# A change to a kernel

A Trainium2 kernel in raw Bass. Each change is traced through the code before it is run; then its result is given, and at the end why.

## The inputs

From the reference program:

~~~python
kernel_name = 'mk_decoder_postln_d1_seqx_r8_6ca796'
~~~

The reference program's inputs, by name, type and shape:

~~~text
x: float32 [32, 128, 128]
ctx_1024: float32 [32, 128, 128]
mask_BxS2_bf0: bool [32, 128]
L0_attn_wq: float32 [128, 128]
L0_attn_wk: float32 [128, 128]
L0_attn_wv: float32 [128, 128]
L0_attn_wo: float32 [128, 128]
L0_xattn_Wq: float32 [128, 128]
L0_xattn_bq: float32 [128]
L0_xattn_Wk: float32 [128, 128]
L0_xattn_bk: float32 [128]
L0_xattn_Wv: float32 [128, 128]
L0_xattn_bv: float32 [128]
L0_ffn_Wr: float32 [8, 128]
L0_ffn_br: float32 [8]
L0_ffn_W1: float32 [8, 512, 128]
L0_ffn_b1: float32 [8, 512]
L0_ffn_W2: float32 [8, 128, 512]
L0_ffn_b2: float32 [8, 128]
L0_ffn_gamma: float32 [128]
L0_ffn_beta: float32 [128]
~~~

## The kernel

This version passes the check below. Parts that the changes do not touch are left out, as marked.

~~~python
from contextlib import ExitStack
import concourse.bass as bass
from concourse import mybir
def decoder_layer(nc, x, ctx_1024, mask, wq, wk, wv, wo, Wq, bq, Wk, bk, Wv, bv,
                  Wr, br, W1, b1, W2, b2, gamma, beta, out):
    F32, BF16, F16 = mybir.dt.float32, mybir.dt.bfloat16, mybir.dt.float16
    U8, U32, I32 = mybir.dt.uint8, mybir.dt.uint32, mybir.dt.int32
    ALU, ACT, AX = mybir.AluOpType, mybir.ActivationFunctionType, mybir.AxisListType
    B, P, D = x.shape
    H, HD = 16, D // 16
    E, F = W1.shape[0], W1.shape[1]
    FC = F // P
    TB = 4
    T = B // TB
    NT = TB * P
    HS = 64
    HR = P // HS
    HG = H // HR
    X_SCALE = 8.0
    HP = 10
    NEG = -1e30
    ROUND = 1.5 * 2.0 ** 23
    A_STEPS, B_STEPS, C_STEPS = 84, 80, 96
    CREDIT = 16
    ctx = ExitStack()
    with ctx:
        def sb(name, shape, dt=F32):
            return ctx.enter_context(nc.sbuf_tensor(name, shape, dt))
        counters = []
        def sem(name):
            s = ctx.enter_context(nc.semaphore(name))
            counters.append(s)
            return s
        def after(eng, s, n):
            eng.wait_ge(s, n + CREDIT)
        def after_dma(eng, s, n):
            eng.wait_ge(s, 16 * (n + CREDIT))
        class Chain:
            def __init__(self, eng, s):
                self.eng, self.s, self.n, self.turn = eng, s, 0, 0
            def __call__(self, instruction):
                instruction.then_inc(self.s, 1)
                self.n += 1
            def settle(self):
                self.eng.wait_ge(self.s, self.n + self.turn)
        X = sb("X", [P, B, D])
        Y = sb("Y", [P, B, D])
# ... lines 48 to 55 left out
        W_T = sb("W_T", [P, 3, D])
# ... lines 57 to 75 left out
        b2_parts = sb("b2_parts", [3 * E, 3, D], BF16)
        ident = sb("ident", [P, P])
        ident16 = sb("ident16", [P, P], BF16)
        ones = sb("ones", [P, P])
# ... lines 80 to 88 left out
        PS = ctx.enter_context(nc.psum_tensor("PS", [P, 8, 512], F32))
        x_sq = ctx.enter_context(nc.semaphore("x_sq"))
        x_ms = ctx.enter_context(nc.semaphore("x_ms"))
        x_rms = ctx.enter_context(nc.semaphore("x_rms"))
        x_scaled = ctx.enter_context(nc.semaphore("x_scaled"))
        w1_in = ctx.enter_context(nc.semaphore("w1_in"))
        w_int_ready = ctx.enter_context(nc.semaphore("w_int_ready"))
        w_ready = ctx.enter_context(nc.semaphore("w_ready"))
        w_scaled = ctx.enter_context(nc.semaphore("w_scaled"))
        w_top_ready = ctx.enter_context(nc.semaphore("w_top_ready"))
        small_psum = ctx.enter_context(nc.semaphore("small_psum"))
        small_ready = ctx.enter_context(nc.semaphore("small_ready"))
        wT_psum = ctx.enter_context(nc.semaphore("wT_psum"))
        w_high = ctx.enter_context(nc.semaphore("w_high"))
        x0_in = ctx.enter_context(nc.semaphore("x0_in"))
        x_in = ctx.enter_context(nc.semaphore("x_in"))
        w_in = ctx.enter_context(nc.semaphore("w_in"))
        xw_in = ctx.enter_context(nc.semaphore("xw_in"))
        ffn_in = ctx.enter_context(nc.semaphore("ffn_in"))
        out_done = ctx.enter_context(nc.semaphore("out_done"))
        consts = ctx.enter_context(nc.semaphore("consts"))
        prep_pe = ctx.enter_context(nc.semaphore("prep_pe"))
        prep_dve = ctx.enter_context(nc.semaphore("prep_dve"))
        prep_act = ctx.enter_context(nc.semaphore("prep_act"))
        prep_pool = ctx.enter_context(nc.semaphore("prep_pool"))
        w_abs_ready = ctx.enter_context(nc.semaphore("w_abs_ready"))
        w_split = ctx.enter_context(nc.semaphore("w_split"))
        b1_psum = ctx.enter_context(nc.semaphore("b1_psum"))
        dve_chain = ctx.enter_context(nc.semaphore("dve_chain"))
        act_chain = ctx.enter_context(nc.semaphore("act_chain"))
        pool_chain = ctx.enter_context(nc.semaphore("pool_chain"))
        ssq1 = sb("ssq1", [P, B])
        amax1 = sb("amax1", [P, B])
        rms1 = sb("rms1", [P, B])
        clip1 = sb("clip1", [P, B])
        rec1 = sb("rec1", [P, B])
        s1 = sb("s1", [P, B])
        inv1 = sb("inv1", [P, B])
        inv1sq = sb("inv1sq", [P, B])
        w_qk = sb("w_qk", [P, 1])
        c_qk = sb("c_qk", [P, B])
        c_v = sb("c_v", [P, B])
        xq_f = sb("xq_f", [P, TB, D])
        xq = sb("xq", [P, TB, D], BF16)
        xqT = sb("xqT", [P, TB, P], BF16)
        qkv = sb("qkv", [P, 4, 3 * D])
        QK = sb("QK", [P, 4, 2, H, HS], BF16)
        QKT = sb("QKT", [P, 8, HG, P], BF16)
        prod1 = QK[:].rearrange("p a b c d -> p (a b c d)").bitcast(F32).rearrange("p (a b) -> p a b", a=2)
        prod2 = QKT[:].rearrange("p a b c -> p (a b c)").bitcast(F32).rearrange("p (a b) -> p a b", a=2)
        S1 = sb("S1", [P, H * H])
        S1m = sb("S1m", [P, 2, H])
        S1d = sb("S1d", [P, 2, H * H])
        E1 = sb("E1", [P, 2, H * H])
        E1sum = sb("E1sum", [P, 2, H])
        E1inv = sb("E1inv", [P, 4, H])
        hctx = sb("hctx", [P, 2, D])
        ysq = sb("ysq", [P, TB, D])
        ssq2 = sb("ssq2", [P, TB])
        ms2 = sb("ms2", [P, TB])
        amax2 = sb("amax2", [P, TB])
        rms2 = sb("rms2", [P, TB])
        clip2 = sb("clip2", [P, TB])
        rec2 = sb("rec2", [P, TB])
        s2 = sb("s2", [P, TB])
        f2 = sb("f2", [P, TB])
        yq_f = sb("yq_f", [P, TB, D])
        yq = sb("yq", [P, TB, D], BF16)
        yqT = sb("yqT", [P, TB, P], BF16)
        z1 = sb("z1", [P, TB, D])
        bn1 = sb("bn1", [P, TB, 6])
        mv1 = sb("mv1", [P, TB, 2])
        ve1 = sb("ve1", [P, TB])
        rstd1 = sb("rstd1", [P, TB])
        shuffle = nc.dram_tensor("shuffle", [B, H, P, HD], F32, kind="Internal").ap()
        xq_ready = sem("xq_ready")
        xqT_psum = sem("xqT_psum")
        xqT_ready = sem("xqT_ready")
        qkv_psum = sem("qkv_psum")
        qkv_ready = sem("qkv_ready")
        qk_prod = sem("qk_prod")
        s1_ready = sem("s1_ready")
        e1_ready = sem("e1_ready")
        av_prod = sem("av_prod")
        qk_share = sem("qk_share")
        av_share = sem("av_share")
        s_psum = sem("s_psum")
        hctx_psum = sem("hctx_psum")
        hctx_ready = sem("hctx_ready")
        shuffled = sem("shuffled")
        y_in = sem("y_in")
        ysq_ready = sem("ysq_ready")
        ms2_ready = sem("ms2_ready")
        rms2_ready = sem("rms2_ready")
        yq_ready = sem("yq_ready")
        yqT_psum = sem("yqT_psum")
        yqT_ready = sem("yqT_ready")
        wo_psum = sem("wo_psum")
        z1_ready = sem("z1_ready")
        ve1_ready = sem("ve1_ready")
        rstd1_ready = sem("rstd1_ready")
        x1_ready = sem("x1_ready")
        x1s = sb("x1s", [P, TB, D])
# ... lines 192 to 197 left out
        HO = 8 * (HD + 1)
        VF = 8 * (HO + HD + 1)
# ... lines 200 to 206 left out
        PT = W1_raw[:].rearrange("p (a h) q -> p a h q", a=2)
# ... lines 208 to 298 left out
        stored = sem("stored")
        def bc(ap, n):
            return ap.unsqueeze(2).broadcast_to((ap.shape[0], ap.shape[1], n))
        def batch(t, i):
            return bass.ds(TB * t + i, 1)
        def tile(t):
            return bass.ds(TB * t, TB)
# ... lines 306 to 321 left out
        def slots(j, side, first, end, by=1):
            return QK[:, j, side, :, 0:6 * HD].rearrange("p h (s d) -> p h s d", d=HD)[:, :, first:end:by, :]
        def heads(ap):
            return ap.rearrange("p (h d) -> p h d", h=H)
        def banks(a):
            return PS[:, 2 * a:2 * a + 2, :]
        def half_heads(ap, a):
            pat = "p (g r) q -> p r g q" if len(ap.shape) == 3 else "p (g r) -> p r g"
            return ap[:, 8 * a:8 * a + 8].rearrange(pat, r=HR)
        def qk_products(eng, i, first, end):
            n = end - first
            q = qkv[:, i, 0:D].rearrange("p (d h a) -> p d h a", a=1, d=HD)[:, :, first:end, :]
            k = qkv[:, i, D:2 * D].rearrange("p (d a t) -> p d a t", a=1, t=H)
            return eng.tensor_tensor(prod1[:, i % 2, :].rearrange("p (d h t) -> p d h t", d=HD, h=H)[:, :, first:end, :],
                                     q.broadcast_to((P, HD, n, H)), k.broadcast_to((P, HD, n, H)), ALU.mult)
        def av_products(eng, i, first, end):
            n = end - first
            a = E1[:, i % 2, H * first:H * end].rearrange("p (h t a) -> p t h a", a=1, t=H)
            v = qkv[:, i, 2 * D:].rearrange("p (t a d) -> p t a d", a=1, t=H)
            return eng.tensor_tensor(prod2[:, i % 2, :].rearrange("p (t h d) -> p t h d", t=H, h=H)[:, :, first:end, :],
                                     a.broadcast_to((P, H, n, HD)), v.broadcast_to((P, H, n, HD)), ALU.mult)
        expert_slots = {(0, 3): ((), (0,)), (1, 0): ((1,), (2,)), (1, 1): ((3,), (4,)), (1, 2): ((5,), (6,)),
                        (1, 3): ((7,), ())}
        W_BANKS = (5, 4)
        def experts_at(u, j, end):
            return expert_slots.get((u, j), ((), ()))[end] if isinstance(u, int) else ()
        def diagonal(b):
            return v_frame[:, b].rearrange("p a (n c) -> p a n c", n=8)[:, :, :, 0:HD + 1]
        NC = E * FC
        def prepared(g):
            return (1, g + 2) if g + 2 < E else (0, g + 2 - E)
        block = ctx.enter_context(nc.Block())
        def bcast_dma(eng, dst, src, s):
            eng.dma_start(dst, src.rearrange("(a n) -> a n", a=1).broadcast_to((P, src.shape[0]))).then_inc(s, 16)
# ... lines 356 to 399 left out
        def _(pool):
# ... lines 401 to 421 left out
            ch.settle()
            pool.tensor_tensor(sel[:], bc(diag[:, 0, :], P), sel[:], ALU.mult).then_inc(consts, 1)
            pool.memset(xa[:, :, D - 1], 1.0).then_inc(consts, 1)
            pool.wait_ge(x_ms, 1)
            pool.tensor_tensor(rms1[:, 0:TB], ssq1[:, 0:TB], half[:, 0:TB], ALU.pow).then_inc(x_rms, 1)
            def a_turn(u, parity, there):
                first = isinstance(u, int) and u == 0
                for j in range(TB):
                    k = TB * u + j
                    l, i = divmod(j - 1, TB)
                    if there(-l):
                        after(pool, qkv_ready, k)
                        after(pool, s1_ready, k - 2)
                        qk_products(pool, i, 0, HP).then_inc(qk_prod, 1)
                    l, i = divmod(j - 2, TB)
                    if there(-l):
                        after(pool, e1_ready, k - 1)
                        after(pool, hctx_ready, k - 3)
                        av_products(pool, i, 0, HP).then_inc(av_prod, 1)
                    if first and j == 2:
                        pool.wait_ge(x_ms, 2)
# ... lines 443 to 466 left out
            def b_turn(u, parity, there):
# ... lines 468 to 471 left out
                for j in range(TB):
                    k = TB * u + j
                    if there(0):
                        after(pool, split_ready, k)
                        after(pool, high_ready, k + 1)
                        for side in range(2):
                            ch(pool.tensor_tensor(heads(qk_rest[:, side]), heads(qk_f[:, j % 2, side]),
                                                  slots(j, side, 4, 5)[:, :, 0, :], ALU.subtract))
                        ch.settle()
                        pool.tensor_tensor(QK[:, j, 1, :, 6 * HD], ones[:, 0:H],
# ... lines 482 to 487 left out
                        for side, low in enumerate((5, 2)):
                            last = pool.tensor_tensor(slots(j, side, low, low + 1)[:, :, 0, :], heads(qk_rest[:, side]),
                                                      slots(j, side, 1, 2)[:, :, 0, :], ALU.subtract)
                            if side == 0:
                                ch(last)
# ... lines 493 to 497 left out
            def c_turn(u, parity, there):
                for n in range(NC):
                    if n % FC == 2:
                        split_tile, e = prepared(n // FC)
                        if there(split_tile):
# ... lines 503 to 508 left out
                            pool.tensor_tensor(x_lo[:, e % 4, :], xe[:, e % 2, :], x_hi[:, e % 4, :],
                                               ALU.subtract).then_inc(xsplit_ready, 1)
                    if n == 7 and there(2):
                        after(pool, ve3_ready, u - 1)
# ... lines 513 to 519 left out
        def _(pe):
            pe.wait_ge(consts, 7)
            pe.wait_ge(prep_dve, 1)
            pe.matmul(PS[:, 0, 0:4], ones[:], w_abs[:], start=True, stop=True).then_inc(prep_pe, 1)
            pe.transpose(PS[:, 1, 0:B], mask_f[:], ident[0:B, 0:B]).then_inc(prep_pe, 1)
            pe.wait_ge(w_int_ready, 1)
            for n in range(4):
# ... lines 527 to 529 left out
            def expert(g):
                if g >= 1:
                    pe.wait_ge(w_split, g)
                for n in range(4):
                    pe.transpose(PS[:, W_BANKS[0], n * P:(n + 1) * P], W1_raw[:, 4 * g + n, :], ident[:])
                    last = pe.transpose(PS[:, W_BANKS[1], n * P:(n + 1) * P],
                                        W2_raw[:, g, n * P:(n + 1) * P], ident[:])
                last.then_inc(wT_psum, 1)
            def a_turn(u, parity, there):
                for j in range(TB):
# ... lines 540 to 543 left out
                    if there(-l):
                        after(pe, av_prod, k - 2)
                        after(pe, av_share, k - 2)
                        after(pe, hctx_ready, k - 3)
                        for t in range(H):
                            last = pe.matmul(PS[:, 6, 0:D], ident[:], prod2[:, i % 2, D * t:D * (t + 1)],
                                             start=(t == 0), stop=(t == H - 1))
                        last.then_inc(hctx_psum, 1)
                    if j == 0 and there(0):
                        after(pe, xq_ready, u + 1)
                        after(pe, xqT_ready, u)
                        for i in range(TB):
                            last = pe.transpose(PS[:, 0, i * 64:i * 64 + 64].bitcast(BF16), xq[:, i, :], ident16[:])
                        last.then_inc(xqT_psum, 1)
                        after(pe, xqT_ready, u + 1)
                    if there(0):
                        after(pe, qkv_ready, k - 1)
                        pe.matmul(PS[:, 1 + j % 2, 0:3 * D], xqT[:, j, :],
                                  w_intT[:, 0:3, :].rearrange("p a d -> p (a d)"),
                                  start=True, stop=True).then_inc(qkv_psum, 1)
                    if j == 0 and there(2):
                        after(pe, yq_ready, u - 1)
                        after(pe, yqT_ready, u - 2)
                        for i in range(TB):
                            last = pe.transpose(PS[:, 3, i * 64:i * 64 + 64].bitcast(BF16), yq[:, i, :], ident16[:])
                        last.then_inc(yqT_psum, 1)
                    if j == 1 and there(2):
                        after(pe, yqT_ready, u - 1)
                        after(pe, z1_ready, u - 2)
                        for i in range(TB):
                            last = pe.matmul(PS[:, 4, i * D:(i + 1) * D], yqT[:, i, :], w_intT[:, 3, :],
                                             start=True, stop=True)
                        last.then_inc(wo_psum, 1)
                    l, i = divmod(j - 1, TB)
                    if there(-l) and i % 2 == 0:
                        after(pe, qk_prod, k)
                        after(pe, qk_share, k)
                        after(pe, s1_ready, k - 2)
                        for d in range(HD):
                            last = pe.matmul(PS[:, 7, 0:H * H], ident[:], prod1[:, 0, H * H * d:H * H * (d + 1)],
                                             start=(d == 0), stop=(d == HD - 1))
                        last.then_inc(s_psum, 1)
                    if isinstance(u, int) and u == 0:
                        if j == 0:
                            pe.wait_ge(w1_in, 16 * 4)
                            pe.transpose(PS[:, 3, 0:E * FC], b1_rows[:], ident[0:E * FC, 0:E * FC]).then_inc(b1_psum, 1)
                        if j == 2:
                            pe.wait_ge(w_ready, 1)
                            pe.transpose(PS[:, 3, 64:64 + E], Wr_raw[:], ident[0:E, 0:E])
                            pe.wait_ge(xw_in, 16 * 8)
                            for n in range(3):
                                last = pe.transpose(PS[:, 3, (n + 1) * D:(n + 2) * D], W_raw[:, n, :], ident[:])
                            last.then_inc(small_psum, 1)
                            pe.wait_ge(ffn_in, 16 * 4)
                    for g in experts_at(u, j, 1):
                        expert(g)
            turns(pe, 2, a_turn)
            after(pe, z1_ready, T)
            after(pe, qkv_ready, B)
            def b_turn(u, parity, there):
                if there(0):
                    after(pe, x1s_ready, u + 1)
                    after(pe, qT_ready, TB * u - 1)
                    for i in range(TB):
                        last = pe.transpose(PS[:, 4, i * P:(i + 1) * P], x1s[:, i, :], ident[:])
                    last.then_inc(x1T_psum, 1)
                    after_dma(pe, ctx_in, u + 1)
                    after(pe, kT_ready, TB * u - 1)
                    for i in range(TB):
                        last = pe.transpose(PS[:, 5, i * P:(i + 1) * P], cs[:, i, :], ident[:])
                    last.then_inc(cT_psum, 1)
                def spread(bank, j, side, ready):
                    for g in range(HG):
                        last = pe.transpose(PS[:, bank, g * 64:(g + 1) * 64].bitcast(BF16),
                                            QK[:, j, side, HR * g:HR * g + HR, :].rearrange("p h r -> p (h r)"),
                                            ident16[:])
                    last.then_inc(ready, 1)
                def half_scores(a, left, right, used, ready):
                    for g in range(HG // 2):
                        for r in range(HR):
                            rows = slice(HS * r, HS * r + used)
                            last = pe.matmul(PS[:, 2 * a + r, g * P:(g + 1) * P], left[rows, HG // 2 * a + g, :],
                                             right[rows, HG // 2 * a + g, :], start=True, stop=True)
                    last.then_inc(ready, 1)
                for j in range(TB):
# ... lines 629 to 645 left out
                    if there(-((j - 6) // TB)):
                        after(pe, outT_ready, k - 5)
                        for a in range(2):
                            last = pe.transpose(PS[:, 7, a * HO:(a + 1) * HO], outT[:, a * P:(a + 1) * P],
                                                ident[0:HO, 0:HO])
                        last.then_inc(out_psum, 1)
                    l, i = divmod(j - 3, TB)
                    if there(-l):
                        after(pe, m_ready, k - 2)
                        after(pe, qT_ready, k - 1 if there(-((j - 2) // TB)) else B)
                        after(pe, qmT_ready, k - 3)
                        spread(4, i, 0, qmT_psum)
# ... lines 658 to 662 left out
                    def half_outputs(a):
                        l, i = divmod(j - 5, TB)
                        if there(-l):
                            after(pe, p_ready, 2 * (k - 5) + a + 1)
                            after(pe, att_ready, k - 5)
                            after(pe, v_ready, k - 4)
                            for n in range(8):
                                last = pe.matmul(PS[0:HO, 7, a * P:(a + 1) * P], v_frame[:, i % 2, a, HO * n:HO * (n + 1)],
                                                 PT[:, i % 2, 8 * a + n, :], start=(n == 0), stop=(n == 7))
                            if a == 1:
                                last.then_inc(pv_psum, 1)
                    def half_shifted(a):
                        l, i = divmod(j - 4, TB)
                        if there(-l):
                            after(pe, qmT_ready, k - 3)
                            after(pe, max_done, 2 * (k - 2) + a + 1 if there(-((j - 2) // TB)) else 2 * B)
                            after(pe, p_ready, 2 * (k - 5) + a + 1)
                            half_scores(a, KT[:, i], QmT[:, i % 2], 6 * HD + 4, scoreT_psum)
# ... lines 681 to 690 left out
            def c_turn(u, parity, there):
                def down(n, lag):
                    i = NC * (u - lag) + n
                    after(pe, h_lo_ready, i + 1)
                    o = PS[:, 4 + (parity - lag) % 2, :]
                    pe.matmul(o, W2_hi[:, n, :], h_hi[:, n % 4, :], start=False, stop=False)
                    pe.matmul(o, W2_hi[:, n, :], h_lo[:, n % 4, :], start=False, stop=False)
                    pe.matmul(o, W2_lo[:, n, :], h_hi[:, n % 4, :], start=False,
                              stop=(n == NC - 1)).then_inc(down_done, 1)
                for n in range(NC):
# ... lines 701 to 729 left out
                    if n == 4 and there(2):
                        after(pe, oT_ready, u - 1)
                        after(pe, rwT_ready, u if there(1) else T)
                        for i in range(TB):
                            last = pe.transpose(PS[:, 7, i * D:(i + 1) * D], oT[:, i * P:(i + 1) * P], ident[:])
                        last.then_inc(y3_psum, 1)
                    if n == 8 and there(0):
# ... lines 737 to 739 left out
                        for i in range(TB):
                            last = pe.transpose(PS[:, 7, i * P:(i + 1) * P], xa[:, i, :], ident[:])
                        last.then_inc(xaT_psum, 1)
                    if n == 11 and there(0):
# ... lines 744 to 756 left out
        def _(act):
            def x_squares(first, end):
                for b in range(first, end):
                    last = act.activation(Y[:, b, :], X[:, b, :], ACT.Square, accum_out=ssq1[:, b:b + 1])
                last.then_inc(x_sq, 1)
# ... lines 762 to 769 left out
            def high_weights(g):
                act.wait_ge(wT_psum, g + 1)
                for n, hi in enumerate((W1_hi, W2_hi)):
                    last = act.activation(hi[:, FC * g:FC * g + FC, :].rearrange("p a d -> p (a d)"),
                                          PS[:, W_BANKS[n], :], ACT.Copy, scale=w_scale[:, n:n + 1])
                last.then_inc(w_high, 1)
            def a_turn(u, parity, there):
                for j in range(TB):
                    k = TB * u + j
                    l, i = divmod(j - 2, TB)
                    if there(-l):
                        after(act, s1_ready, k - 1)
                        after(act, av_prod, k - 3)
                        act.activation(E1[:, i % 2, :], S1d[:, i % 2, :], ACT.Exp,
                                       scale=c_qk[:, batch(u + l, i)]).then_inc(e1_ready, 1)
                    for g in experts_at(u, j, 0):
# ... lines 786 to 790 left out
                    if there(0):
                        after(act, qkv_psum, k + 1)
                        after(act, av_prod, k - 3)
                        after(act, s1_ready, k - 2)
                        act.copy(qkv[:, j, :], PS[:, 1 + j % 2, 0:3 * D]).then_inc(qkv_ready, 1)
                    if isinstance(u, int) and u == 0 and j == 1:
                        act.wait_ge(x_in, 16)
                        x_squares(TB, B)
                    if isinstance(u, int) and u == 0 and j == 3:
                        act.wait_ge(small_psum, 1)
                        act.copy(Wr_T[:], PS[:, 3, 64:64 + E])
                        act.copy(W_T[:].rearrange("p a d -> p (a d)"), PS[:, 3, D:4 * D]).then_inc(small_ready, 1)
                        act.wait_ge(w_scaled, 1)
                    for g in experts_at(u, j, 1):
                        high_weights(g)
                    if j == 3 and there(1):
                        after_dma(act, y_in, TB * u)
                        after(act, ms2_ready, u - 1)
                        for i in range(TB):
                            last = act.activation(ysq[:, i, :], Y[:, batch(u - 1, i), :], ACT.Square,
                                                  accum_out=ssq2[:, i:i + 1])
                        last.then_inc(ysq_ready, 1)
                    if j == 0 and there(2):
                        after(act, yqT_psum, u - 1)
                        after(act, wo_psum, u - 2)
                        act.copy(yqT[:].rearrange("p a d -> p (a d)"), PS[:, 3, 0:256].bitcast(BF16)).then_inc(yqT_ready, 1)
            turns(act, 2, a_turn)
            after(act, frames_clear, 1)
            def b_turn(u, parity, there):
                if there(0):
                    after(act, x1T_psum, u + 1)
                    after(act, proj_psum, TB * u)
                    act.copy(x1T[:].rearrange("p a d -> p (a d)"), PS[:, 4, :]).then_inc(x1T_ready, 1)
                    after(act, cT_psum, u + 1)
                    act.copy(cT[:].rearrange("p a d -> p (a d)"), PS[:, 5, :]).then_inc(cT_ready, 1)
                for j in range(TB):
                    k = TB * u + j
                    if there(-((j - 6) // TB)):
                        after(act, pv_psum, k - 5)
                        act.copy(outT, PS[0:HO, 7, 0:2 * P]).then_inc(outT_ready, 1)
                    if there(0):
# ... lines 832 to 841 left out
                    def half_exp(a):
                        l, i = divmod(j - 4, TB)
                        if there(-l):
                            after(act, scoreT_psum, 2 * (k - 4) + a + 1)
                            act.activation(half_heads(PT[:, i % 2], a), banks(a).rearrange("p r (g q) -> p r g q", q=P),
                                           ACT.Exp, scale=HD ** -0.5).then_inc(p_ready, 1)
# ... lines 848 to 885 left out
        def _(dve):
            ch = Chain(dve, dve_chain)
            step, settle = ch, ch.settle
            def settle_apart():
                settle()
                dve.memset(spare[:], 0.0)
            dve.wait_ge(w_in, 16 * 5)
            step(dve.tensor_copy(mask_f[:], mask8[:]))
            settle()
            dve.tensor_reduce(w_abs[:], w_raw[:], AX.X, ALU.add, apply_absolute_value=True).then_inc(prep_dve, 1)
            dve.wait_ge(x0_in, 16)
            step(dve.tensor_reduce(amax1[:, 0:TB], X[:, 0:TB, :], AX.X, ALU.max, apply_absolute_value=True))
            dve.wait_ge(x_sq, 1)
            dve.tensor_scalar(ssq1[:, 0:TB], ssq1[:, 0:TB], 1.0 / D, 1e-6, ALU.mult, ALU.add).then_inc(x_ms, 1)
            dve.wait_ge(prep_pe, 2)
            step(dve.tensor_scalar(w_mean[:], PS[:, 0, 0:4], 1.0 / (D * D), 1e-5, ALU.mult, ALU.max))
            step(dve.tensor_scalar(mask_neg[:], PS[:, 1, 0:B], NEG, None, ALU.mult))
            settle()
            step(dve.reciprocal(w_inv[:], w_mean[:]))
            settle()
            step(dve.tensor_tensor(w_t[:], w_raw[:], bc(w_inv[:], D), ALU.mult))
            settle()
            step(dve.tensor_scalar(w_t[:], w_t[:], ROUND, -ROUND, ALU.add, ALU.add))
            settle()
            dve.tensor_scalar(w_int[:], w_t[:], 1.0, -1.0, ALU.min, ALU.max).then_inc(w_int_ready, 1)
            step(dve.tensor_tensor(w_qk[:], w_mean[:, 0:1], w_mean[:, 1:2], ALU.mult))
            def x_scales(first, end):
                b = slice(first, end)
                step(dve.tensor_tensor(clip1[:, b], amax1[:, b], rms1[:, b], ALU.mult))
                settle()
                step(dve.tensor_scalar(clip1[:, b], clip1[:, b], 1e-5, None, ALU.max))
                settle()
                step(dve.reciprocal(rec1[:, b], clip1[:, b]))
# ... lines 919 to 927 left out
            def center_weights():
                dve.wait_ge(w1_in, 16 * 4)
                step(dve.tensor_tensor(W1_raw[:, :, 0:D - 1], W1_raw[:, :, 0:D - 1],
                                       W1_raw[:, :, D - 1:D].broadcast_to((P, E * FC, D - 1)), ALU.subtract))
                step(dve.tensor_scalar(Wr_raw[:, 0:D - 1], Wr_raw[:, 0:D - 1], Wr_raw[:, D - 1:D], None, ALU.subtract))
                settle()
                step(dve.tensor_copy(Wr_raw[:, D - 1:D], br_col[:]))
                dve.wait_ge(b1_psum, 1)
                dve.tensor_copy(W1_raw[:, :, D - 1], PS[:, 3, 0:E * FC]).then_inc(w_ready, 1)
            def largest_weights():
                dve.wait_ge(w_ready, 1)
                dve.wait_ge(ffn_in, 16 * 4)
                step(dve.tensor_reduce(w_top_abs[:, 0:1], W1_raw[:].rearrange("p a d -> p (a d)"), AX.X, ALU.max,
                                       apply_absolute_value=True))
                step(dve.tensor_reduce(w_top_abs[:, 1:2], W2_raw[:].rearrange("p a d -> p (a d)"), AX.X, ALU.max,
                                       apply_absolute_value=True))
                settle()
                dve.tensor_scalar(w_top_abs[:], w_top_abs[:], 1e-12, None, ALU.max).then_inc(w_abs_ready, 1)
            def weight_scales():
                dve.wait_ge(w_top_ready, 1)
# ... lines 948 to 950 left out
                for n, target in enumerate((4, 9)):
                    step(dve.tensor_scalar(scale_bits[:, n:n + 1], top_bits[:, n:n + 1], -1.0,
                                           float((254 + target) << 23), ALU.mult, ALU.add))
                settle()
                dve.tensor_scalar(b2_scale[:], w_scale[:, 0:1], w_scale[:, 1:2], X_SCALE, ALU.mult, ALU.mult
# ... lines 956 to 961 left out
                settle()
                step(dve.tensor_tensor(b2_rest[:, 0, :], b2_rep[:], b2_parts[:, 0, :], ALU.subtract))
                settle()
                step(dve.tensor_copy(b2_parts[:, 1, :], b2_rest[:, 0, :]))
                settle()
                step(dve.tensor_tensor(b2_rest[:, 1, :], b2_rest[:, 0, :], b2_parts[:, 1, :], ALU.subtract))
                settle()
                step(dve.tensor_copy(b2_parts[:, 2, :], b2_rest[:, 1, :]))
            def low_weights(g):
                dve.wait_ge(w_high, g + 1)
                for n, (hi, lo) in enumerate(((W1_hi, W1_lo), (W2_hi, W2_lo))):
                    last = dve.scalar_tensor_tensor(lo[:, FC * g:FC * g + FC, :].rearrange("p a d -> p (a d)"),
                                                    PS[:, W_BANKS[n], :], w_scale[:, n:n + 1],
                                                    hi[:, FC * g:FC * g + FC, :].rearrange("p a d -> p (a d)"),
                                                    ALU.mult, ALU.subtract)
                    if n == 0:
                        step(last)
                last.then_inc(w_split, 1)
            def norm_stats(z, bn, mv, ve, ready):
                for i in range(TB):
                    step(dve.bn_stats(bn[:, i, :], z[:, i, :]))
                settle_apart()
                for i in range(TB):
                    step(dve.bn_aggr(mv[:, i, :], bn[:, i, :]))
                settle()
                dve.tensor_scalar(ve[:], mv[:, :, 1], 1e-5, None, ALU.add).then_inc(ready, 1)
            def norm_apply(o, z, mv, rstd):
                for i in range(TB):
                    last = dve.tensor_scalar(o(i), z[:, i, :], mv[:, i, 0:1], rstd[:, i:i + 1], ALU.subtract, ALU.mult)
                    if i < TB - 1:
                        step(last)
                return last
            def a_turn(u, parity, there):
                first = isinstance(u, int) and u == 0
                for j in range(TB):
                    k = TB * u + j
                    l2, i2 = divmod(j - 2, TB)
                    if there(-l2):
                        after(dve, e1_ready, k - 3)
                        if i2 % 2 == 0:
                            after(dve, s_psum, 2 * u + j // 2)
                            s = PS[:, 7, 0:H * H]
                        else:
                            after(dve, qk_prod, k - 1)
                            s = S1[:]
                            step(dve.tensor_reduce(s, prod1[:, 1, :].rearrange("p (d a) -> p a d", d=HD),
                                                   AX.X, ALU.add))
                            settle()
                        s = s.rearrange("p (h t) -> p h t", h=H)
                        step(dve.tensor_reduce(S1m[:, i2 % 2, :], s, AX.X, ALU.max))
                        settle()
                        dve.tensor_tensor(S1d[:, i2 % 2, :].rearrange("p (h t) -> p h t", h=H), s,
                                          bc(S1m[:, i2 % 2, :], H), ALU.subtract).then_inc(s1_ready, 1)
                    if j == 0 and there(0):
                        after(dve, xqT_psum, u)
                        for i in range(TB):
                            step(dve.tensor_scalar(xq_f[:, i, :], X[:, batch(u, i), :], rms1[:, batch(u, i)],
                                                   s1[:, batch(u, i)], ALU.mult, ALU.mult))
                        settle()
                        dve.tensor_scalar(xq[:], xq_f[:], ROUND, -ROUND, ALU.add, ALU.add).then_inc(xq_ready, 1)
                    l1, i1 = divmod(j - 1, TB)
                    if there(-l1):
                        after(dve, qkv_ready, k)
                        qk_products(dve, i1, HP, H).then_inc(qk_share, 1)
                    if there(-l2):
                        after(dve, e1_ready, k - 1)
                        av_products(dve, i2, HP, H).then_inc(av_share, 1)
                        step(dve.tensor_reduce(E1sum[:, i2 % 2, :], E1[:, i2 % 2, :].rearrange("p (h t) -> p h t", h=H),
                                               AX.X, ALU.add))
                        settle()
                        step(dve.reciprocal(E1inv[:, i2, :], E1sum[:, i2 % 2, :]))
                    for g in experts_at(u, j, 0):
                        low_weights(g)
                    l3, i3 = divmod(j - 3, TB)
                    if there(-l3):
                        after(dve, hctx_psum, k - 2)
                        after_dma(dve, shuffled, k - 4)
                        dve.scalar_tensor_tensor(hctx[:, i3 % 2, :].rearrange("p (h d) -> p h d", h=H),
                                                 PS[:, 6, 0:D].rearrange("p (h d) -> p h d", h=H),
                                                 c_v[:, batch(u + l3, i3)], bc(E1inv[:, i3, :], HD),
                                                 ALU.mult, ALU.mult).then_inc(hctx_ready, 1)
                    if first and j == 1:
                        center_weights()
                        largest_weights()
                    if first and j == 2:
                        dve.wait_ge(x_in, 16)
                        step(dve.tensor_reduce(amax1[:, TB:B], X[:, TB:B, :], AX.X, ALU.max, apply_absolute_value=True))
                        dve.wait_ge(x_sq, 2)
                        dve.tensor_scalar(ssq1[:, TB:B], ssq1[:, TB:B], 1.0 / D, 1e-6, ALU.mult, ALU.add).then_inc(x_ms, 1)
                    if first and j == 3:
                        dve.wait_ge(x_rms, 2)
                        x_scales(TB, B)
                        weight_scales()
                    for g in experts_at(u, j, 1):
                        low_weights(g)
                    if j == 3 and there(1):
                        after_dma(dve, y_in, TB * u)
                        step(dve.tensor_reduce(amax2[:], Y[:, tile(u - 1), :], AX.X, ALU.max, apply_absolute_value=True))
                        after(dve, ysq_ready, u)
                        dve.tensor_scalar(ms2[:], ssq2[:], 1.0 / D, 1e-6, ALU.mult, ALU.add).then_inc(ms2_ready, 1)
                    if j == 0 and there(2):
                        after(dve, rms2_ready, u - 1)
                        after(dve, yqT_psum, u - 2)
                        step(dve.tensor_tensor(clip2[:], amax2[:], rms2[:], ALU.mult))
                        settle()
                        step(dve.tensor_scalar(clip2[:], clip2[:], 1e-5, None, ALU.max))
                        settle()
                        step(dve.reciprocal(rec2[:], clip2[:]))
                        step(dve.tensor_scalar(f2[:], clip2[:], 1.0 / 127, w_mean[:, 3:4], ALU.mult, ALU.mult))
                        settle()
                        step(dve.tensor_scalar(s2[:], rec2[:], 127.0, None, ALU.mult))
                        settle()
                        for i in range(TB):
                            step(dve.tensor_scalar(yq_f[:, i, :], Y[:, batch(u - 2, i), :], rms2[:, i:i + 1],
                                                   s2[:, i:i + 1], ALU.mult, ALU.mult))
                        settle()
                        dve.tensor_scalar(yq[:], yq_f[:], ROUND, -ROUND, ALU.add, ALU.add).then_inc(yq_ready, 1)
                    if j == 2 and there(2):
                        after(dve, wo_psum, u - 1)
                        for i in range(TB):
                            last = dve.scalar_tensor_tensor(z1[:, i, :], PS[:, 4, i * D:(i + 1) * D], f2[:, i:i + 1],
                                                            X[:, batch(u - 2, i), :], ALU.mult, ALU.add)
                            if i < TB - 1:
                                step(last)
# ... lines 1086 to 1088 left out
                    if j == 3 and there(2):
                        after(dve, rstd1_ready, u - 1)
                        norm_apply(lambda i: X[:, batch(u - 2, i), :], z1, mv1, rstd1).then_inc(x1_ready, 1)
            turns(dve, 2, a_turn, ch, A_STEPS)
            def b_turn(u, parity, there):
                for j in range(TB):
                    k = TB * u + j
                    def half_max(a):
                        if there(-((j - 2) // TB)):
                            after(dve, score_psum, 2 * (k - 2) + a + 1)
                            dve.tensor_reduce(half_heads(m2[:], a), banks(a).rearrange("p r (g t) -> p r g t", t=P),
                                              AX.X, ALU.max).then_inc(max_done, 1)
                    half_max(0)
                    if there(0):
# ... lines 1103 to 1105 left out
                        p = PS[:, 6, 0:3 * D].rearrange("p (a d) -> p a d", a=3)
                        step(dve.tensor_tensor(Va[:, TB * parity + j], p[:, 2], b_qkv[:, 2], ALU.add))
                        dve.tensor_tensor(qk_f[:, j % 2], p[:, 0:2], b_qkv[:, 0:2], ALU.add).then_inc(qkv_copied, 1)
                    l, i = divmod(j - 6, TB)
                    if there(-l):
                        after(dve, out_psum, k - 5)
                        o = PS[:, 7, 0:H * (HD + 1)].rearrange("p (h d) -> p h d", h=H)
                        step(dve.tensor_scalar(sum2[:], o[:, :, HD], 1e-30, None, ALU.max))
                        settle()
                        step(dve.reciprocal(rsum2[:], sum2[:]))
                        settle()
                        dve.tensor_tensor(att2[:, i, :].rearrange("p (h d) -> p h d", h=H), o[:, :, 0:HD],
                                          bc(rsum2[:], HD), ALU.mult).then_inc(att_ready, 1)
                    half_max(1)
                    l, i = divmod(j - 1, TB)
# ... lines 1121 to 1126 left out
                    if there(-l):
# ... lines 1128 to 1132 left out
                        settle()
                        step(dve.tensor_tensor(m_rest[:, 0], m_neg[:], parts3[:, :, 0], ALU.subtract))
                        settle()
                        step(dve.tensor_copy(parts3[:, :, 1], m_rest[:, 0]))
                        settle()
                        dve.tensor_tensor(parts3[:, :, 2], m_rest[:, 0], parts3[:, :, 1], ALU.subtract
                                          ).then_inc(m_ready, 1)
                    if j == 1 and there(2):
                        after(dve, att_ready, TB * (u - 1))
                        step(dve.tensor_tensor(z2[:], att2[:], X[:, tile(u - 2), :], ALU.add))
                        settle()
                        norm_stats(z2, bn2, mv2, ve2, ve2_ready)
                    if j == 3 and there(2):
                        after(dve, rstd2_ready, u - 1)
                        norm_apply(lambda i: X[:, batch(u - 2, i), :], z2, mv2, rstd2).then_inc(x2_ready, 1)
            turns(dve, 2, b_turn, ch, B_STEPS)
            after(dve, x2_ready, T)
            gb = gam[:].unsqueeze(1).broadcast_to((P, TB, D))
            be = bet[:].unsqueeze(1).broadcast_to((P, TB, D))
            def c_turn(u, parity, there):
                for n in range(NC):
                    if there(1):
                        after(dve, h_hi_ready, NC * (u - 1) + n + 1)
                        dve.scalar_tensor_tensor(h_lo[:, n % 4, :], PS[:, n % 4, :], 0.0, h_hi[:, n % 4, :],
                                                 ALU.max, ALU.subtract).then_inc(h_lo_ready, 1)
                    if n % FC == 1:
                        lag, e = prepared(n // FC)
# ... lines 1160 to 1168 left out
                    if n == 14 and there(0):
# ... lines 1170 to 1174 left out
                        settle()
                        dve.tensor_tensor(gap[:], top[:, :, 1], top[:, :, 0], ALU.subtract).then_inc(gap_ready, 1)
                    if n == 15 and there(0):
                        for i in range(TB):
# ... lines 1179 to 1208 left out
                    if n == 5 and there(2):
                        after(dve, y3_psum, u - 1)
                        dve.tensor_tensor(z3[:], PS[:, 7, :].rearrange("p (a d) -> p a d", a=TB), X[:, tile(u - 2), :],
                                          ALU.add).then_inc(z3_ready, 1)
                        after(dve, z3_ready, u - 1)
                        norm_stats(z3, bn3, mv3, ve3, ve3_ready)
# ... lines 1215 to 1233 left out
_INS = ["x", "ctx_1024", "mask_BxS2_bf0", "L0_attn_wq", "L0_attn_wk", "L0_attn_wv", "L0_attn_wo",
        "L0_xattn_Wq", "L0_xattn_bq", "L0_xattn_Wk", "L0_xattn_bk", "L0_xattn_Wv", "L0_xattn_bv",
        "L0_ffn_Wr", "L0_ffn_br", "L0_ffn_W1", "L0_ffn_b1", "L0_ffn_W2", "L0_ffn_b2", "L0_ffn_gamma", "L0_ffn_beta"]
def kernel(**inputs):
# ... lines 1238 to 1243 left out
    for name in _INS:
        a = _np.ascontiguousarray(inputs[name])
        arrays[f"in_{name}_dram"] = a
        args.append(nc.dram_tensor(f"in_{name}_dram", a.shape, _mybir.dt.from_np(a.dtype), kind="ExternalInput").ap())
    args.append(nc.dram_tensor("out_dram", inputs["x"].shape, _mybir.dt.float32, kind="ExternalOutput").ap())
# ... lines 1249 to 1252 left out
~~~

## The check

Each version is built for the chip and then run in the instruction-level simulator with its race detector on. The run must end, and the outputs must be finite and agree with the reference within bounds. A version can fail by a data race, a semaphore race, a deadlock, NaN or inf, wrong values, a read of memory that it has not written, or a refusal by the build. The simulator fills memory that was never written with NaN and refuses most reads of bytes that still belong to an earlier tile.

## Change 1, to the kernel above

~~~diff
--- before.py
+++ after.py
@@ -17,10 +17,10 @@
     HR = P // HS
     HG = H // HR
     X_SCALE = 8.0
-    HP = 10
+    HP = 14
     NEG = -1e30
     ROUND = 1.5 * 2.0 ** 23
-    A_STEPS, B_STEPS, C_STEPS = 84, 80, 96
+    A_STEPS, B_STEPS, C_STEPS = 112, 80, 96
     CREDIT = 16
     ctx = ExitStack()
     with ctx:
@@ -136,8 +136,8 @@
         QKT = sb("QKT", [P, 8, HG, P], BF16)
         prod1 = QK[:].rearrange("p a b c d -> p (a b c d)").bitcast(F32).rearrange("p (a b) -> p a b", a=2)
         prod2 = QKT[:].rearrange("p a b c -> p (a b c)").bitcast(F32).rearrange("p (a b) -> p a b", a=2)
-        S1 = sb("S1", [P, H * H])
-        S1m = sb("S1m", [P, 2, H])
+        S1 = sb("S1", [P, D])
+        S1m = sb("S1m", [P, H])
         S1d = sb("S1d", [P, 2, H * H])
         E1 = sb("E1", [P, 2, H * H])
         E1sum = sb("E1sum", [P, 2, H])
@@ -170,7 +170,6 @@
         s1_ready = sem("s1_ready")
         e1_ready = sem("e1_ready")
         av_prod = sem("av_prod")
-        qk_share = sem("qk_share")
         av_share = sem("av_share")
         s_psum = sem("s_psum")
         hctx_psum = sem("hctx_psum")
@@ -561,13 +560,13 @@
                         pe.matmul(PS[:, 1 + j % 2, 0:3 * D], xqT[:, j, :],
                                   w_intT[:, 0:3, :].rearrange("p a d -> p (a d)"),
                                   start=True, stop=True).then_inc(qkv_psum, 1)
-                    if j == 0 and there(2):
+                    if j == 1 and there(2):
                         after(pe, yq_ready, u - 1)
                         after(pe, yqT_ready, u - 2)
                         for i in range(TB):
                             last = pe.transpose(PS[:, 3, i * 64:i * 64 + 64].bitcast(BF16), yq[:, i, :], ident16[:])
                         last.then_inc(yqT_psum, 1)
-                    if j == 1 and there(2):
+                    if j == 2 and there(2):
                         after(pe, yqT_ready, u - 1)
                         after(pe, z1_ready, u - 2)
                         for i in range(TB):
@@ -575,12 +574,11 @@
                                              start=True, stop=True)
                         last.then_inc(wo_psum, 1)
                     l, i = divmod(j - 1, TB)
-                    if there(-l) and i % 2 == 0:
+                    if there(-l):
                         after(pe, qk_prod, k)
-                        after(pe, qk_share, k)
                         after(pe, s1_ready, k - 2)
                         for d in range(HD):
-                            last = pe.matmul(PS[:, 7, 0:H * H], ident[:], prod1[:, 0, H * H * d:H * H * (d + 1)],
+                            last = pe.matmul(PS[:, 7, 0:D], ident[:], prod1[:, i % 2, H * H * d:H * H * d + D],
                                              start=(d == 0), stop=(d == HD - 1))
                         last.then_inc(s_psum, 1)
                     if isinstance(u, int) and u == 0:
@@ -810,7 +808,7 @@
                             last = act.activation(ysq[:, i, :], Y[:, batch(u - 1, i), :], ACT.Square,
                                                   accum_out=ssq2[:, i:i + 1])
                         last.then_inc(ysq_ready, 1)
-                    if j == 0 and there(2):
+                    if j == 1 and there(2):
                         after(act, yqT_psum, u - 1)
                         after(act, wo_psum, u - 2)
                         act.copy(yqT[:].rearrange("p a d -> p (a d)"), PS[:, 3, 0:256].bitcast(BF16)).then_inc(yqT_ready, 1)
@@ -998,20 +996,20 @@
                     l2, i2 = divmod(j - 2, TB)
                     if there(-l2):
                         after(dve, e1_ready, k - 3)
-                        if i2 % 2 == 0:
-                            after(dve, s_psum, 2 * u + j // 2)
-                            s = PS[:, 7, 0:H * H]
-                        else:
-                            after(dve, qk_prod, k - 1)
-                            s = S1[:]
-                            step(dve.tensor_reduce(s, prod1[:, 1, :].rearrange("p (d a) -> p a d", d=HD),
-                                                   AX.X, ALU.add))
-                            settle()
-                        s = s.rearrange("p (h t) -> p h t", h=H)
-                        step(dve.tensor_reduce(S1m[:, i2 % 2, :], s, AX.X, ALU.max))
-                        settle()
-                        dve.tensor_tensor(S1d[:, i2 % 2, :].rearrange("p (h t) -> p h t", h=H), s,
-                                          bc(S1m[:, i2 % 2, :], H), ALU.subtract).then_inc(s1_ready, 1)
+                        after(dve, qk_prod, k - 1)
+                        own = S1[:].rearrange("p (h t) -> p h t", t=H)
+                        summed = PS[:, 7, 0:D].rearrange("p (h t) -> p h t", t=H)
+                        less = S1d[:, i2 % 2, :].rearrange("p (h t) -> p h t", h=H)
+                        step(dve.tensor_reduce(S1[:], prod1[:, i2 % 2, :].rearrange("p (d a) -> p a d", d=HD)[:, D:2 * D, :],
+                                               AX.X, ALU.add))
+                        settle()
+                        step(dve.tensor_reduce(S1m[:, H // 2:H], own, AX.X, ALU.max))
+                        after(dve, s_psum, k - 1)
+                        step(dve.tensor_reduce(S1m[:, 0:H // 2], summed, AX.X, ALU.max))
+                        settle()
+                        step(dve.tensor_tensor(less[:, H // 2:H], own, bc(S1m[:, H // 2:H], H), ALU.subtract))
+                        dve.tensor_tensor(less[:, 0:H // 2], summed, bc(S1m[:, 0:H // 2], H), ALU.subtract
+                                          ).then_inc(s1_ready, 1)
                     if j == 0 and there(0):
                         after(dve, xqT_psum, u)
                         for i in range(TB):
@@ -1022,7 +1020,7 @@
                     l1, i1 = divmod(j - 1, TB)
                     if there(-l1):
                         after(dve, qkv_ready, k)
-                        qk_products(dve, i1, HP, H).then_inc(qk_share, 1)
+                        step(qk_products(dve, i1, HP, H))
                     if there(-l2):
                         after(dve, e1_ready, k - 1)
                         av_products(dve, i2, HP, H).then_inc(av_share, 1)
@@ -1059,7 +1057,7 @@
                         step(dve.tensor_reduce(amax2[:], Y[:, tile(u - 1), :], AX.X, ALU.max, apply_absolute_value=True))
                         after(dve, ysq_ready, u)
                         dve.tensor_scalar(ms2[:], ssq2[:], 1.0 / D, 1e-6, ALU.mult, ALU.add).then_inc(ms2_ready, 1)
-                    if j == 0 and there(2):
+                    if j == 1 and there(2):
                         after(dve, rms2_ready, u - 1)
                         after(dve, yqT_psum, u - 2)
                         step(dve.tensor_tensor(clip2[:], amax2[:], rms2[:], ALU.mult))
~~~

### Trace

1. Hunks in order.
 - `HP` 10 to 14: Pool takes indices 0..13 of both products, DVE 14..15. `A_STEPS` 84 to 112.
 - `S1` becomes [P, D], `S1m` becomes [P, H], with no parity slot.
 - Semaphore `qk_share` is removed.
 - PE: yq transposes (bank 3) move from j=0 to j=1; wo matmuls (bank 4) move from j=1 to j=2.
 - PE: score sums now run for every batch, on `prod1[:, i % 2]`, first D columns of each d, into bank 7; the `qk_share` wait goes.
 - ACT: the `yqT` copy moves to j=1.
 - DVE: the score block is rewritten. Half comes from bank 7 and half from its own reduce. Its product share is stepped on the chain, and the yq block moves to j=1.

2. Shapes. D = 128 and H = 16, so HD = 8. QK holds 4·2·16·64 = 8192 bf16, which is 4096 fp32 and splits into 2 x 2048; 8·256 = 2048 fits one slot. PE reads `H * H * d:H * H * d + D`, columns 0..127 of each d, which is heads 0..7. DVE's `[:, D:2 * D, :]` is heads 8..15. `own` is 8 x 16 and `summed` is 8 x 16, so the two halves cover `S1d` exactly. The bank 7 output is 128 fp32, inside one 2 KiB bank, and VectorE reads only one PSUM input per instruction. Shapes are legal.

3. Does the chain count match 112? Old turn: scores 1+2+1+2 = 6, E1sum and reciprocal 8, xq_f 4, amax2 1, yq block 9, z1 3, norm_stats 8 and norm_apply 3, total 42. Twice that is 84. New turn: scores 4·4 = 16 and the product share 4, so 42 − 6 + 20 = 56, and twice that is 112. The constant agrees with the count (`turns` is partly left out).

4. Does DVE read products before they are written? At trip k it handles batch k−2 and waits `after(dve, qk_prod, k - 1)`, which covers heads 8..13 of batch k−2. Heads 14..15 were stepped at trip k−1, and a `settle()` follows the E1sum reduce in that trip. At trip 1 of turn 0 there is no E1sum block, but `center_weights()` calls `settle()`. Closed for the first and later trips.

5. PE's read of `prod1` touches heads 0..7, all Pool's, so `after(pe, qk_prod, k)` alone covers the data. Pool overwrites slot (k−1)%2 after `after(pool, s1_ready, k - 2)`. That means batch k−3 is finished, and DVE had then waited for `s_psum` of the same batch. The slot is safe.

6. `S1m` without parity: could batch k−1 overwrite it under the last subtract of batch k−2? Within trip k, DVE later runs `after(dve, e1_ready, k - 1)`. ACT raised that only after `after(act, s1_ready, k - 1)`, so the subtract is complete. `S1` is settled through the chain. These hold.

7. Bank 7 is now written for every batch. At trip k, PE writes the sums of batch k−1 into `PS[:, 7, 0:D]`. The previous contents, batch k−2, are read by DVE at trip k: the max over `summed` and the subtract of `summed`, the latter raising `s1_ready` to k−1. Question: does PE wait for that? The printed wait is `after(pe, s1_ready, k - 2)`, which is batch k−3 finished. That distance suited the old code, where bank 7 held only even batches.

8. Could another wait supply the order? The removed `after(pe, qk_share, k)` would have: DVE's share for batch k−1 comes at trip k after the score block of batch k−2. It is gone. `after(pe, qk_prod, k)` comes from Pool, which waited only for `s1_ready` k−2 and `qkv_ready` k. ACT's copy behind `qkv_ready` k belongs to trip k−1, after the exp of batch k−3. `av_share` k−2 is DVE's trip k−1. `xq_ready` u+1 closes j=0 where `there(0)` holds and `yq_ready` closes j=1 from u=2, but nothing printed closes j=2.

9. First trips by hand, u=0, j=2, k=2. PE waits `qkv_ready` 1 for its qkv matmul, then `qk_prod` 2 and `s1_ready` 0, and starts batch 1 into bank 7. Pool reached `qk_prod` 2 with `qkv_ready` 2 and `s1_ready` 0, so DVE is not involved. PE's `w_ready` wait of j=2 stands after this matmul in its program. DVE, before its trip 2 block, runs `center_weights()` and `largest_weights()`, the latter waiting `ffn_in`. Only then does it wait `s_psum` 1 and read batch 0 from bank 7. Nothing orders PE's eight matmuls of batch 1 against those two reads.

10. Is it harmless in hardware terms? The Trainium skill's PSUM page says a TensorE write and a VectorE access to one bank and quadrant at the same time are a collision, and the chip does not arbitrate. Here both touch the same columns too, with `start=True` overwriting batch 0's sums. In a middle turn, trip j=2 has the same gap: `yqT_ready` u−1 and `z1_ready` u−2 are the added waits there, and neither covers DVE's trip j=2 block.

11. The moved yq work: DVE j=1 writes `yq`, PE j=1 transposes, ACT j=1 copies, PE j=2 multiplies, and DVE j=2 reads bank 4 behind `wo_psum`. DVE's j=1 score block needs sums PE issued a trip earlier, so no cycle appears. Two-part `S1d` writes end in the instruction that raises `s1_ready`, behind the first half on DVE's FIFO queue.

12. Weighing: shapes, counts, `prod1`, `S1m` and the shifted block close. Bank 7 does not: its reuse distance shrank from two batches to one while the wait stayed at k−2 and `qk_share` was dropped. The unordered pair appears as early as batch 1, and late DVE makes overwritten sums likely as well; the detector should report the unordered access first. The forecast is a data race on PSUM bank 7.

Verdict before the run: it fails with a data race (chance of passing: 4 in 100).

### Result

The version failed with a data race.

~~~text
PsumBankConflict: PSUM bank conflict (core 0): DVE READ(PS) and the earlier PE WRITE(PS) both use PSUM bank 7, partitions 0-31, and nothing orders them: the earlier instruction is PE instruction #30 and engine DVE is only synchronized with PE instructions through #21.
Prior Instruction I-1412 :  PE Matmult out=[dt.float32@PS_set+3584:[[4096, 128], [1, 128]]] in=[dt.float32@QK_set+3840:[[4096, 128], [1, 128]], dt.float32@ident_set:[[128, 128], [1, 128]]] start_tensor_calc=False stop_tensor_calc=True tile_size=(128, 128) tile_position=(0, 0)  update:S[s_psum]++1
Current Instruction I-6895 : DVE TensorReduce wait:S[s_psum]>=17 out=[dt.float32@S1m_set:[[16, 128], [1, 8]]] in=[dt.float32@PS_set+3584:[[4096, 128], [16, 8], [1, 16]]] op=AluOpType.max axis=AxisListType.X  update:S[dve_chain]++1
~~~

## Trying a fix

Steps 7 and 9 found this. DVE's max, waiting for `s_psum` 17 (1 plus `CREDIT`), reads batch 0; PE #30, source offset 3840, is batch 1's last matmul. The slip is the kept `k - 2`; PE needs `s1_ready` at `k - 1` before overwriting bank 7.

~~~diff
--- before.py
+++ after.py
@@ -577,5 +577,5 @@
                     if there(-l):
                         after(pe, qk_prod, k)
-                        after(pe, s1_ready, k - 2)
+                        after(pe, s1_ready, k - 1)
                         for d in range(HD):
                             last = pe.matmul(PS[:, 7, 0:D], ident[:], prod1[:, i % 2, H * H * d:H * H * d + D],
~~~

Count `k - 1` is raised by the last subtract of batch k-2, behind both DVE reads of bank 7. DVE's block at trip k needs only PE's sums from trip k-1, and the printed waits before it also look earlier, so no cycle appears. The chain count stays 112. The remaining risk is a fault in left-out lines, such as `turns` or Pool's part in the moved yq work. Chance of passing: 88 in 100.

The patched version passed the check.

The patched version passed the check in the simulator; it was not run on a chip. The patch cures the fault: the added order is the one that the reuse of bank 7 by every batch needs. It gives up letting PE start batch k−1's score sums before DVE's score block for batch k−2 ends. The rest of the change stays. The forecast's risk in left-out lines did not show in this run.

## Why change 1 failed

The deciding rule is the message's and the Trainium skill's on PSUM: engines sharing a bank and quadrant must be ordered.

In the passing kernel `i % 2 == 0` let only even batches use bank 7, so the wait at k−2 was exact there.

A chip could give wrong results: simultaneous access collides, and a late DVE would read batch 1's sums as batch 0's (not run).

The trace in hindsight. The forecast was right, by the right cause. Step 7 decided it, by setting the one-batch reuse of bank 7 against the k−2 wait. Step 9's first trip is the reported pair, and step 8 rightly found that no other printed wait closes j=2.

Step 3's sums recount to 42 and 56 per turn, so 84 and 112, though `turns` and the z1 statistics call are left out. The patched version changes only the wait and passes, so in the simulator that count, the product slots, `S1m` without parity and the shifted yq work raised no further fault. Step 12's overwritten sums were not shown by a run.

To carry over. When a change makes a buffer be reused sooner, as here a PSUM bank by every batch instead of every second one, recount each writer's wait against the new reuse distance, and check what a removed semaphore also ordered.
